# A change to a kernel

A Trainium2 kernel in raw Bass. Each change is traced through the code before it is run; then its result is given, and at the end why.

## The inputs

From the reference program:

~~~python
kernel_name = 'mk_vit_tower_cls_d1_tok_img256_r4_c111fc'
~~~

The reference program's inputs, by name, type and shape:

~~~text
x: float32 [128, 64, 64, 3]
cls_tok: float32 [1, 1, 64]
L0_tok_fc0_w: float32 [3, 32]
L0_tok_fc0_b: float32 [32]
L0_tok_ln0_g: float32 [32]
L0_tok_ln0_b: float32 [32]
L0_tok_w1r: float32 [4, 32, 32, 12, 12]
L0_tok_w1i: float32 [4, 32, 32, 12, 12]
L0_tok_w2r: float32 [4, 32, 32, 12, 12]
L0_tok_w2i: float32 [4, 32, 32, 12, 12]
L0_tok_conv_w: float32 [4, 32, 32]
L0_tok_conv_b: float32 [4, 32]
L0_tok_ln_g: float32 [4, 32]
L0_tok_ln_b: float32 [4, 32]
L0_tok_fc1_w: float32 [32, 128]
L0_tok_fc1_b: float32 [128]
L0_tok_fc2_w: float32 [128, 64]
L0_tok_fc2_b: float32 [64]
L0_tok_fc3_w: float32 [64, 1]
L0_tok_fc3_b: float32 [1]
L0_attn_W_xproj: float32 [64, 64]
L0_attn_W_xbproj: float32 [16, 64]
L0_attn_W_dt: float32 [64, 16]
L0_attn_b_dt: float32 [64]
L0_attn_A_log: float32 [64, 16]
L0_attn_D_skip: float32 [64]
L0_attn_W_out: float32 [64, 64]
L0_ffn_ln1_w: float32 [64]
L0_ffn_ln2_w: float32 [64]
L0_ffn_wq: float32 [64, 64]
L0_ffn_wk: float32 [32, 64]
L0_ffn_wv: float32 [32, 64]
L0_ffn_wo: float32 [64, 64]
L0_ffn_router_w: float32 [8, 64]
L0_ffn_w1: float32 [8, 170, 64]
L0_ffn_w2: float32 [8, 64, 170]
L0_ffn_w3: float32 [8, 170, 64]
~~~

## The kernel

This version passes the check below. Parts that the changes do not touch are left out, as marked.

~~~python
from contextlib import ExitStack
import concourse.bass as bass
import numpy as np
from concourse import mybir
F32 = mybir.dt.float32
ACT = mybir.ActivationFunctionType
ALU = mybir.AluOpType
AX = mybir.AxisListType
NI = 128
S = 64
C = 32
LAYERS = 4
# ... lines 13 to 16 left out
PX = 2048
CH = 512
# ... lines 19 to 36 left out
    ga = np.kron(np.eye(2), bx.T)
# ... lines 38 to 72 left out
def build_tokenizer(nc, io, place, h0, debug=None):
    pairs = NI // 2
    halves = pairs // 2
    with ExitStack() as ctx:
        def sb(name, shape):
            return ctx.enter_context(nc.sbuf_tensor("sb_" + name, shape, F32))
        def sem(name):
            return ctx.enter_context(nc.semaphore(name))
        table = sb("table", [128, max(p[2] for p in place.values())])
        def const(name):
            r, a, b = place[name]
            return table[0:r, a:b]
# ... lines 85 to 100 left out
        ones = sb("ones", [128, 128])
        gain = sb("gain", [128, 1])
# ... lines 103 to 108 stand in the diff
        fc3_bias = sb("fc3_bias", [128, 1])
        act_in = [sb(f"act_in{p}", [128, PX]) for p in range(2)]
        z_in = [sb(f"z_in{p}", [4 * B24, 2 * 8 * T26]) for p in range(2)]
        v_sb = sb("v_sb", [116, 1024])
        zeros = sb("zeros", [128, CH])
        square = [sb(f"square{p}", [128, 16 * (C + 1)]) for p in range(2)]
# ... lines 115 to 118 left out
        act_px = [sb(f"act_px{p}", [128, CH]) for p in range(2)]
        minus_half = sb("minus_half", [128, 16])
        unit = [sb(f"unit{p}", [128, CH]) for p in range(2)]
        act_out = [sb(f"act_out{p}", [128, PX]) for p in range(2)]
        pix = [sb(f"pix{p}", [128, PX]) for p in range(2)]
        f1_sb = sb("f1_sb", [128, 32 * T26])
# ... lines 125 to 132 stand in the diff
        w_mix = [sb(f"w_mix{p}", [128, NK * MODE]) for p in range(2)]
# ... lines 134 to 136 left out
        H = [ctx.enter_context(nc.psum_tensor(f"H{j}", [128, CH], F32)) for j in range(4)]
        TC = ctx.enter_context(nc.psum_tensor("TC", [128, CH], F32))
        TP = ctx.enter_context(nc.psum_tensor("TP", [128, CH], F32))
        M = [ctx.enter_context(nc.psum_tensor(f"M{j}", [128, CH], F32)) for j in range(2)]
        table_in = sem("table_in")
        param_in = sem("param_in")
        layer_in = sem("layer_in")
# ... lines 144 to 148 left out
        zl = [sem(f"z_loaded{p}") for p in range(2)]
        st_a = [sem(f"act_stored{p}") for p in range(2)]
        st_x = [sem(f"f2_stored{p}") for p in range(2)]
        st_h = [sem(f"head_stored{p}") for p in range(2)]
        a_done = sem("stepA_done")
        v_ready = sem("v_ready")
# ... lines 155 to 158 left out
        unit_ready = sem("unit_ready")
        tc_ready = sem("tc_ready")
        act_ready = sem("act_ready")
# ... lines 162 to 180 left out
        fc1_done = sem("fc1_done")
        fc1_act = sem("fc1_act")
# ... lines 183 to 197 stand in the diff
            if first:
                at_least(e, h_ready, 8 * P + 4 * p - 4)
                e.dma_start(image_in[p][:, :], images[n]).then_inc(ld[p], 16)
                return
            at_least(e, h_ready, 8 * P + 4 * p - 4)
            e.dma_start(act_in[p][:, :], act_d[n]).then_inc(ld[p], 16)
            for i in range(2):
                e.dma_start(z_in[p][:, :].rearrange("q (g i m) -> q i g m", g=8, i=2)[:, i],
# ... lines 206 to 213 stand in the diff
            e.wait_ge(f2_ready, 2 * P + p + 1)
# ... lines 215 to 221 stand in the diff
            return (g0 + j - lag, 1 - p, j - lag + 4) if back else None
        def pe_mid(e, P, p, front, back, first, layer):
            it = 2 * P + p
            g0 = 4 * it
            def inverse_x():
                e.wait_ge(ld[p] if first else zl[p], 16 * (P + 1) if first else 32 * (P - halves + 1))
                at_least(e, f1_ready, 2 * (it - 1))
                gb = const("gb").rearrange("q (h t n) -> q t h n", h=2, t=2)
# ... lines 230 to 240 left out
            def conv(j):
                if j == 0:
                    e.wait_ge(ld[p], 16 * (P + 1))
                    e.wait_ge(y_s, 48 * (layer + 1))
                at_least(e, unit_ready, g0 + j - 3)
                for u in range(4):
                    b = 4 * j + u
                    e.matmul(H[j][:, 128 * u:128 * u + 128], act_in[p][:, 128 * b:128 * b + 128],
                             conv_block[:, :], start=(u == 0), stop=False, skip_group_check=True)
            def inverse_y(j):
                if j == 0:
                    e.wait_ge(v_ready, 2 * it + 2)
                if first:
                    at_least(e, unit_ready, g0 + j - 3)
                    e.matmul(H[j][:, :], image_t[:, 128 * (j // 2):128 * (j // 2) + 128],
                             fc0_block[:, 512 * (j % 2):512 * (j % 2) + 512],
                             start=True, stop=True).then_inc(h_ready, 1)
                    return
                at = 64 * (j % 2)
                e.matmul(H[j][:, :], const("ga")[at:at + 52, :], v_sb[at:at + 52, CH * (j // 2):CH * (j // 2) + CH],
                         start=False, stop=True, skip_group_check=True).then_inc(h_ready, 1)
            def to_channels(c, q, k):
                e.wait_ge(px_ready, c + 1)
                at_least(e, act_ready, c)
                for u in range(4):
                    mm = e.transpose(TC[:, 128 * u:128 * u + 128], act_px[k % 2][:, 128 * u:128 * u + 128],
                                     const("ident"))
                mm.then_inc(tc_ready, 1)
# ... lines 269 to 306 left out
            def squares(j):
                e.wait_ge(h_ready, g0 + j + 1)
                at_least(e, var_ready, g0 + j - 1)
                e.activation(square[j % 2][:, :].rearrange("p (y c) -> p y c", c=C + 1)[:, :, 0:C],
                             H[j][:, :].rearrange("p (y c) -> p y c", c=C), ACT.Square,
                             scale=float(C) ** -0.5).then_inc(sq_ready, 1)
            def gelus(c, q, k):
                e.wait_ge(affine_ready, c + 1)
                at_least(e, tc_ready, c - 1)
                e.activation(act_px[k % 2][:, :], unit[k % 2][:, :], gelu).then_inc(px_ready, 1)
                if k == 0:
                    at_least(e, f1_done, 2 * (it - 1))
                dst = pix[q][:, :].rearrange("p (c x) -> p c x", c=16)[:, :, 32 * k:32 * k + 32]
                e.activation(dst, unit[k % 2][:, :].rearrange("p (x c) -> p c x", c=16), gelu).then_inc(pix_ready, 1)
            def channels_out(c, q, k):
                e.wait_ge(tc_ready, c + 1)
                if k == 0:
                    at_least(e, st_a[q], 16 * P)
                e.activation(act_out[q][:, 512 * k:512 * k + 512], TC[:, :], ACT.Copy).then_inc(act_ready, 1)
# ... lines 326 to 350 left out
        def dve_mid(e, P, p, front, back, first):
            it = 2 * P + p
            g0 = 4 * it
            def variance(j):
                e.wait_ge(sq_ready, g0 + j + 1)
                e.tensor_reduce(var[j][:, :], square[j % 2][:, :].rearrange("p (y c) -> p y c", c=C + 1), AX.X,
                                ALU.add).then_inc(var_ready, 1)
            def normal(c, k):
                rows = unit[k % 2][:, :].rearrange("p (y c) -> p y c", c=C)
                e.wait_ge(rstd_ready, c + 1)
                at_least(e, pix_ready, c - 1)
                e.tensor_tensor(rows, H[k][:, :].rearrange("p (y c) -> p y c", c=C),
                                rstd[k][:, :].unsqueeze(2).to_broadcast([128, 16, C]), ALU.mult).then_inc(unit_ready, 1)
                e.wait_ge(unit_ready, c + 1)
                e.tensor_tensor(rows, rows, gain_row[:, :].unsqueeze(1).to_broadcast([128, 16, C]),
                                ALU.mult).then_inc(scaled, 1)
                e.wait_ge(scaled, c + 1)
                e.tensor_tensor(rows, rows, shift_row[:, :].unsqueeze(1).to_broadcast([128, 16, C]),
                                ALU.add).then_inc(affine_ready, 1)
# ... lines 370 to 376 left out
            for j in range(4):
                if front and j == 2:
                    normal(g0, 0)
                if front and j % 2 == 0:
                    variance(j)
                    variance(j + 1)
                if front and j == 3:
# ... lines 384 to 569 stand in the diff
                return
# ... lines 571 to 591 stand in the diff
        def sp_mix_load(e, m, p, layer):
            q, ky = 2 * m + p, 2 * m + p
            if not (isinstance(m, int) and m == 0):
# ... lines 595 to 689 left out
        def dve_layer(e, n):
# ... lines 691 to 695 left out
            e.tensor_copy(conv_col[:, :], TP[:, 0:C]).then_inc(conv_set, 1)
            e.wait_ge(conv_set, 4 * n + 3)
            e.tensor_tensor(conv_block[:, :].rearrange("p (g o) -> p g o", g=4),
                            const("maskc").rearrange("p (g o) -> p g o", g=4),
                            conv_col[:, :].unsqueeze(1).to_broadcast([128, 4, C]), ALU.mult).then_inc(conv_set, 1)
        def pe_layer(e, n):
# ... lines 702 to 717 stand in the diff
            fori = e.Fori
            e.dma_start(table[:, :], io["tables"]).then_inc(table_in, 16)
            e.dma_start(fc0_rows[0:3, :], io["fc0_w"]).then_inc(param_in, 16)
            e.dma_start(fc0_rows[3:4, :], io["fc0_b"].unsqueeze(0)).then_inc(param_in, 16)
            e.wait_ge(set_up, 5)
            for g in range(4):
                e.dma_start(fc1_rep[32 * g:32 * g + 32, :], io["fc1_w"]).then_inc(param_in, 16)
# ... lines 725 to 762 left out
            def layer_body(layer, last):
# ... lines 764 to 770 left out
                one_pass(False, last, halves * (layer + 1))
            one_pass(True, False, 0)
            with fori(0, LAYERS - 1) as layer:
# ... lines 774 to 780 stand in the diff
            e.wait_ge(table_in, 16)
            e.wait_ge(set_up, 5)
            for bank in (*M, TP):
# ... lines 784 to 796 stand in the diff
                with fori(1, NY // 2 - 1) as m:
                    for p in range(2):
                        pe_mix(e, m, p, layer, True)
# ... lines 800 to 808 stand in the diff
        @block.scalar
        def _(e):
            fori = e.Fori
# ... lines 812 to 819 stand in the diff
                with fori(1, NY // 2) as m:
                    for p in range(2):
                        act_mix(e, m, p, layer)
# ... lines 823 to 829 stand in the diff
        @block.vector
        def _(e):
            fori = e.Fori
# ... lines 833 to 840 left out
            e.tensor_reduce(fc0_mean[:, :], fc0_rows[:, :], AX.X, ALU.add).then_inc(set_up, 1)
            e.wait_ge(set_up, 4)
            e.scalar_tensor_tensor(out=fc0_center[:, :], in0=fc0_mean[:, 0:1].to_broadcast([4, C]), scalar=-1.0 / C,
                                   in1=fc0_rows[:, :], op0=ALU.mult, op1=ALU.add).then_inc(set_up, 1)
            e.wait_ge(prep_pe, 1)
            e.tensor_copy(fc0_rep[:, :], TP[0:97, 0:C]).then_inc(set_up, 1)
            e.wait_ge(set_up, 6)
# ... lines 848 to 858 stand in the diff
                    if more:
                        dve_center(e, m + 1, 0, layer)
                    dve_mix(e, m, 1, layer)
                dve_center(e, 0, 0, layer)
                two_ky(0, True)
                with fori(1, NY // 2 - 1) as m:
# ... lines 865 to 872 stand in the diff
        @block.gpsimd
        def _(e):
# ... lines 875 to 886 stand in the diff
R = 16
NH, HD, NKV = 4, 16, 2
NE = 8
HID = 170
PARTS = 3
HP = -(-HID // PARTS)
Q = 4
GI = 2 * Q
TOK = Q * T
# ... lines 896 to 909 left out
    t["heads"] = np.tile(np.kron(np.eye(NH), np.ones((HD, 1))), (2, 1)) * HD ** -0.5
# ... lines 911 to 915 left out
    at, place, cols = 0, {}, []
# ... lines 917 to 961 left out
        rows = np.zeros((NE, PARTS * HP, D), np.float32)
        rows[:, :HID] = w
        rows = rows.reshape(NE, PARTS, HP, D)
# ... lines 965 to 975 left out
def build_block(nc, io, tplace, wplace, eplace, h0, out):
    groups = NI // GI
    with ExitStack() as ctx:
        def sb(name, shape):
            return ctx.enter_context(nc.sbuf_tensor("blk_" + name, shape, F32))
        def sem(name):
            return ctx.enter_context(nc.semaphore("b_" + name))
# ... lines 983 to 985 left out
        def const(name):
            r, a, b = tplace[name]
            return tables[0:r, a:b]
        def wt(name):
            r, a, b = wplace[name]
            return weights[0:r, a:b]
# ... lines 992 to 998 left out
        wk_rot = sb("wk_rot", [128, 128])
# ... lines 1000 to 1006 stand in the diff
        log = sb("log", [128, TOK])
# ... lines 1008 to 1024 left out
        h1 = sb("h1", [128, TOK])
# ... lines 1026 to 1034 left out
        v_sb = sb("v", [T, GI * D])
# ... lines 1036 to 1042 left out
        st = [sb(f"st{k}", [T, GI]) for k in range(6)]
        silu = [sb(f"silu{p}", [2 * HP, TOK]) for p in range(2)]
        hid = [[sb(f"hid{p}{k}", [2 * HP, TOK]) for k in range(PARTS)] for p in range(2)]
        acc = sb("acc", [T, GI * D])
        part = sb("part", [T, GI * D])
        res = sb("res", [128, TOK])
# ... lines 1049 to 1055 stand in the diff
            p_turned=GI, p_copied=GI, yv=1, y_norm=1, y_turned=1, y_copied=1, wo=1, x2=1, router=1, gate=21,
            gate_exp=1, up=PARTS * NE, silu=PARTS * NE, hidden=PARTS * NE, down=NE, gated=NE, summed=NE - 1, residual=1, res_turned=1,
            fin=1)
        sig = {name: sem(name) for name in PER}
        loaded = sem("weights_loaded")
        experts_in = sem("experts_loaded")
        rows_in = sem("rows_in")
        stored = sem("stored")
        prep = sem("prepared")
        prep_pe = sem("prepared_pe")
        prep_act = sem("prepared_act")
        def wait(e, name, g, c=None):
            e.wait_ge(sig[name], PER[name] * g + (PER[name] if c is None else c))
# ... lines 1069 to 1075 stand in the diff
        @block.sync
        def _(e):
# ... lines 1078 to 1094 stand in the diff
            e.wait_ge(stored, 16 * groups)
        SLOTS = PARTS * (NE + 1)
# ... lines 1097 to 1105 left out
        def _(e):
            e.wait_ge(loaded, 32)
            e.matmul(B[0][:, 0:128], wt("wxr"), wt("wdt"), start=True, stop=True)
# ... lines 1109 to 1115 stand in the diff
                wait(e, "square", g, SQUARED[k] + 1)
                e.matmul(B[2][:, 0:TOK], const("mean"), sqr[:, :], start=True, stop=True).then_inc(sig["variance"], 1)
            def experts_slot(g, n):
                x, k = n // PARTS, n % PARTS
                if x < NE:
# ... lines 1121 to 1125 left out
                    one, two = pair_of(n)
# ... lines 1127 to 1142 left out
                if n == SLOTS - 1:
                    wait(e, "gated", g)
                    for q in range(Q):
                        mm = e.matmul(B[7][0:T, 128 * q:128 * q + 128], res[:, T * q:T * q + T], const("ident"),
# ... lines 1147 to 1158 stand in the diff
                e.matmul(B[0][:, 0:TOK], w_delta[:, :], xn[:, :], start=True, stop=True)
                e.matmul(B[1][:, 0:TOK], w_delta_b[:, :], xf[:, :], start=True, stop=True)
                e.matmul(B[2][:, 0:TOK], wt("wx"), xn[:, :], start=True, stop=True).then_inc(sig["proj"], 1)
                wait(e, "bc", g)
                def spread(row, bank):
# ... lines 1164 to 1319 left out
        def _(e):
            e.wait_ge(prep_pe, 1)
            for k, w in enumerate((w_delta, w_delta_b, wq_rot, wk_rot)):
                e.tensor_copy(w[:, :], B[k][:, 0:128]).then_inc(prep, 1)
            e.tensor_scalar(wskip[:, :], wt("wout"), wt("d_skip"), None, ALU.mult).then_inc(prep, 1)
            e.wait_ge(prep_act, 1)
            e.tensor_scalar(neg_a[:, :], neg_a[:, :], -1.0, None, ALU.mult).then_inc(prep, 1)
            for row in range(3 * NS):
                cp = e.tensor_copy(select[:, 128 * row:128 * row + 128].rearrange("p (i d) -> p i d", i=2),
# ... lines 1329 to 1334 stand in the diff
                    e.tensor_tensor(cen[:, :], src[:, :], B[1][:, 0:TOK], ALU.subtract).then_inc(sig["cen"], 1)
                    src = cen
                if k == 2:
                    e.tensor_tensor(y1[:, :], rs[:, :], rs[:, :], ALU.mult).then_inc(sig["ratio"], 1)
                    wait(e, "ratio", g, 1)
                    e.tensor_tensor(y1[:, :], y1[:, :], B[2][:, 0:TOK], ALU.mult).then_inc(sig["ratio"], 1)
                    wait(e, "ratio", g, 2)
                    e.tensor_scalar(ve[:, :], y1[:, :], eps, None, ALU.add).then_inc(sig["var_eps"], 1)
                else:
                    wait(e, "variance", g, SQUARED[k] + 1)
                    e.tensor_scalar(ve[:, :], B[2][:, 0:TOK], eps, None, ALU.add).then_inc(sig["var_eps"], 1)
                wait(e, "guess", g, k + 1)
                e.tensor_tensor(y1[:, :], y0[:, :], y0[:, :], ALU.mult).then_inc(sig["newton"], 1)
                wait(e, "newton", g, 3 * k + 1)
                e.tensor_tensor(rs[:, :], y1[:, :], ve[:, :], ALU.mult).then_inc(sig["newton"], 1)
                wait(e, "newton", g, 3 * k + 2)
                e.tensor_scalar(y1[:, :], rs[:, :], -0.5, 1.5, ALU.mult, ALU.add).then_inc(sig["newton"], 1)
                wait(e, "newton", g, 3 * k + 3)
                e.tensor_tensor(rs[:, :], y1[:, :], y0[:, :], ALU.mult).then_inc(sig["scale"], 1)
# ... lines 1354 to 1374 left out
            def experts_slot(g, n):
# ... lines 1376 to 1378 left out
                if x < NE:
                    wait(e, "silu", g, n + 1)
                    e.tensor_tensor(hid[x % 2][k][:, :], silu[n % 2][:, :], B[pair_of(n)[1]][0:2 * HP, 0:TOK],
                                    ALU.mult).then_inc(sig["hidden"], 1)
                if n == SLOTS - 1:
                    gated(g, NE - 1)
                    wait(e, "res_turned", g)
                    if isinstance(g, int) and g > 0:
# ... lines 1387 to 1398 stand in the diff
                wait(e, "soft_mag", g)
                for k in range(2):
                    e.tensor_scalar(pos[k][:, :], B[k][:, 0:TOK], wt("b_dt"), 0.0, ALU.add, ALU.max)\
# ... lines 1402 to 1438 left out
                e.tensor_tensor(h1[:, :], h_in[:, :], B[2][:, 0:TOK], ALU.add).then_inc(sig["h1"], 1)
# ... lines 1440 to 1500 left out
                def step(ins):
                    count[0] += 1
                    ins.then_inc(sig["gate"], 1)
                    wait(e, "gate", g, count[0])
# ... lines 1505 to 1555 left out
    h0 = nc.dram_tensor("tokens", (NI, S, S), F32).ap()
# ... lines 1557 to 1581 left out
~~~

## The check

Each version is built for the chip and then run in the instruction-level simulator with its race detector on. The run must end, and the outputs must be finite and agree with the reference within bounds. A version can fail by a data race, a semaphore race, a deadlock, NaN or inf, wrong values, a read of memory that it has not written, or a refusal by the build. The simulator fills memory that was never written with NaN and refuses most reads of bytes that still belong to an earlier tile.

## Change 1, to the kernel above

~~~diff
--- before.py
+++ after.py
@@ -103,6 +103,8 @@
         shift = sb("shift", [128, 1])
         fc1_rep = sb("fc1_rep", [128, 128])
         fc1_bias = sb("fc1_bias", [128, 1])
+        fc1_scaled = sb("fc1_scaled", [128, 128])
+        fc1_shifted = sb("fc1_shifted", [128, 1])
         fc2_w = sb("fc2_w", [128, 64])
         fc2_bias = sb("fc2_bias", [128, 1])
         fc3_pad = sb("fc3_pad", [128, 32])
@@ -125,8 +127,7 @@
         f2_sb = [sb(f"f2_sb{p}", [112, 16 * T26]) for p in range(2)]
         dense1 = [sb(f"dense1_{p}", [128, CH]) for p in range(4)]
         dense2 = [sb(f"dense2_{p}", [128, CH]) for p in range(4)]
-        head_rows = sb("head_rows", [128, CH])
-        head = [sb(f"head{p}", [128, S]) for p in range(2)]
+        head_rows = [sb(f"head_rows{h}", [128, CH]) for h in range(2)]
         w_raw = [sb(f"w_raw{p}", [128, NK * C]) for p in range(2)]
         w_sum = [sb(f"w_sum{p}", [128, NK]) for p in range(2)]
         w_cen = [sb(f"w_cen{p}", [128, NK * C]) for p in range(2)]
@@ -183,15 +184,15 @@
         fc2_done = sem("fc2_done")
         fc2_act = sem("fc2_act")
         fc3_done = sem("fc3_done")
-        head_copied = sem("head_copied")
-        head_turned = sem("head_turned")
+        fold_pe = sem("fold_pe")
+        fold_set = sem("fold_set")
         head_ready = sem("head_ready")
         def at_least(eng, s, n):
             if not isinstance(n, int) or n > 0:
                 eng.wait_ge(s, n)
         images = io["x"].rearrange("(n i) h w c -> n (i h) (w c)", i=2)
         y_view = y_d.rearrange("(n i) q f -> n q i f", i=2)
-        heads = h0.rearrange("(n i) x y -> n (i x) y", i=2)
+        heads = h0.rearrange("n x y -> (n x y)").rearrange("(n h w v f) -> n h v w f", h=2, w=4, v=2, f=CH)
         x_view = x_d.rearrange("(n i) y m -> n i y m", i=2)
         GROUPS = [(0, 4), (4, 4), (8, 4), (12, 1)]
         def sp_load(e, P, p, n, first):
@@ -206,8 +207,10 @@
                             y_d[n * 2 + i].rearrange("q (g m) -> q g m", g=8)).then_inc(zl[p], 16)
         def sp_store(e, P, p, n, last):
             if last:
-                e.wait_ge(head_ready, 8 * (P - 4 * halves) + 4 * p + 4)
-                e.dma_start(heads[n], head[p][:, :]).then_inc(st_h[p], 16)
+                for half in range(2):
+                    e.wait_ge(head_ready, 2 * n + half + 1)
+                    for v in range(2):
+                        e.dma_start(heads[n][half, v], head_rows[half][v:128:32, :]).then_inc(st_h[half], 16)
                 return
             e.wait_ge(act_ready, 8 * P + 4 * p + 4)
             e.dma_start(act_d[n], act_out[p][:, :]).then_inc(st_a[p], 16)
@@ -215,7 +218,8 @@
             for i in range(2):
                 e.dma_start(x_d[n * 2 + i].rearrange("y (b m) -> (y b) m", b=4),
                             f2_sb[p][64 * i:64 * i + 48, :]).then_inc(st_x[p], 16)
-        HEAD0 = 4 * LAYERS * pairs
+        PAIRS0 = LAYERS * pairs
+        HEAD0 = 4 * PAIRS0
         def behind(g0, p, j, lag, front, back):
             if j >= lag:
                 return (g0 + j - lag, p, j - lag) if front else None
@@ -384,186 +388,203 @@
                     normal(g0 + 1, 1)
                 if back and j == 3:
                     spectrum()
-        def pe_last(e, P, p, front, back, layer):
+        FC1 = (M[0], M[1], TP, H[3])
+        def pe_last(e, P, p, front, back, back2, layer):
             it = 2 * P + p
             g0 = 4 * it
-            def bank(j):
-                return H[j % 2]
-            def inverse_x():
-                e.wait_ge(zl[p], 32 * (P - halves + 1))
+            local = it - PAIRS0
+            def inverse_x(u):
+                if u == 0:
+                    e.wait_ge(zl[p], 32 * (P - halves + 1))
+                    at_least(e, head_ready, 2 * local - 3)
+                else:
+                    e.wait_ge(v_ready, 2 * it + 1)
                 gb = const("gb").rearrange("q (h t n) -> q t h n", h=2, t=2)
-                for u in range(2):
-                    if back:
-                        e.wait_ge(fc1_act, 4 * (g0 - HEAD0 - 4) + 3 + u)
-                    for g in range(4):
-                        z = z_in[p][:, 52 * (4 * u + g):52 * (4 * u + g) + 52]
-                        for t in range(2):
-                            mm = e.matmul(M[u][64 * t:64 * t + 52, 128 * g:128 * g + 128], z, gb[:, t], start=True,
-                                          stop=True, skip_group_check=True)
-                    mm.then_inc(a_done, 1)
+                for g in range(4):
+                    z = z_in[p][:, 52 * (4 * u + g):52 * (4 * u + g) + 52]
+                    for t in range(2):
+                        mm = e.matmul(H[2][64 * t:64 * t + 52, 128 * g:128 * g + 128], z, gb[:, t], start=True,
+                                      stop=True, skip_group_check=True)
+                mm.then_inc(a_done, 1)
             def conv(j):
-                at_least(e, unit_ready, g0 + j - 1)
                 if j == 0:
                     e.wait_ge(ld[p], 16 * (P + 1))
                     e.wait_ge(y_s, 48 * (layer + 1))
+                at_least(e, unit_ready, g0 + j - 1)
                 for u in range(4):
                     b = 4 * j + u
-                    e.matmul(bank(j)[:, 128 * u:128 * u + 128], act_in[p][:, 128 * b:128 * b + 128],
+                    e.matmul(H[j % 2][:, 128 * u:128 * u + 128], act_in[p][:, 128 * b:128 * b + 128],
                              conv_block[:, :], start=(u == 0), stop=False, skip_group_check=True)
             def inverse_y(j):
                 if j == 0:
                     e.wait_ge(v_ready, 2 * it + 2)
                 at = 64 * (j % 2)
-                e.matmul(bank(j)[:, :], const("ga")[at:at + 52, :], v_sb[at:at + 52, CH * (j // 2):CH * (j // 2) + CH],
+                e.matmul(H[j % 2][:, :], const("ga")[at:at + 52, :], v_sb[at:at + 52, CH * (j // 2):CH * (j // 2) + CH],
                          start=False, stop=True, skip_group_check=True).then_inc(h_ready, 1)
-            def to_channels(c, q, k):
+            def to_channels(c, k):
                 e.wait_ge(unit_ready, c + 1)
                 at_least(e, act_ready, c)
                 for u in range(4):
                     mm = e.transpose(TC[:, 128 * u:128 * u + 128], unit[k % 2][:, 128 * u:128 * u + 128],
                                      const("ident"))
                 mm.then_inc(tc_ready, 1)
-            def dense1_of(w, c, q, k, j):
-                n = c - HEAD0
-                for v in range(2):
-                    at_least(e, fc1_act, 4 * n + 2 * w + v - 1)
-                    if w == 0 and v == 0:
-                        e.wait_ge(act_ready, c + 1)
-                        if j == 0 and front:
-                            e.wait_ge(v_ready, 2 * it + 2)
-                    at = 32 * (2 * w + v)
-                    e.matmul(M[v][:, :], fc1_rep[at:at + 32, :], act_out[q][at:at + 32, 512 * k:512 * k + 512],
+            def dense1_of(c, q, k):
+                e.wait_ge(act_ready, c + 1)
+                at_least(e, fc2_act, 2 * (c - HEAD0))
+                for r in range(4):
+                    e.matmul(FC1[r][:, :], fc1_scaled[32 * r:32 * r + 32, :],
+                             act_out[q][32 * r:32 * r + 32, 512 * k:512 * k + 512],
                              start=True, stop=True).then_inc(fc1_done, 1)
-            def dense2_of(w, c):
-                n = c - HEAD0
-                e.wait_ge(fc1_act, 4 * n + 2 * w + 2)
-                for v in range(2):
-                    mm = e.matmul((TP, H[3])[w][64 * v:64 * v + 64, :], fc2_w[:, :], dense1[2 * w + v][:, :],
-                                  start=True, stop=True, skip_group_check=True)
-                mm.then_inc(fc2_done, 1)
-            def dense3_of(c, q, k):
-                if k % 2 == 0:
-                    return
-                n = c - HEAD0
-                e.wait_ge(fc2_act, 2 * n + 2)
-                at_least(e, head_ready, n - 1)
+            def dense2_of(c):
+                for w in range(2):
+                    e.wait_ge(fc1_act, 4 * (c - HEAD0) + 2 * w + 2)
+                    for v in range(2):
+                        mm = e.matmul(FC1[w][64 * v:64 * v + 64, :], fc2_w[:, :], dense1[2 * w + v][:, :],
+                                      start=True, stop=True, skip_group_check=True)
+                    mm.then_inc(fc2_done, 1)
+            def dense3_of(c):
+                e.wait_ge(fc2_act, 2 * (c - HEAD0) + 2)
                 for w in range(4):
                     mm = e.matmul(H[2][32 * w:32 * w + 32, :], fc3_pad[:, :], dense2[w][:, :],
                                   start=True, stop=True, skip_group_check=True)
-                mm.then_inc(fc3_done, 2)
-            def turn_heads(c):
-                e.wait_ge(head_copied, c - HEAD0 + 1)
-                for u in range(4):
-                    mm = e.transpose(H[2][:, 128 * u:128 * u + 128], head_rows[:, 128 * u:128 * u + 128],
-                                     const("ident"))
-                mm.then_inc(head_turned, 2)
+                mm.then_inc(fc3_done, 1)
             if front:
-                inverse_x()
-            for j in range(4):
-                two, three, four = (behind(g0, p, j, lag, front, back) for lag in (2, 3, 4))
-                if front and j % 2 == 0:
-                    conv(j)
-                    conv(j + 1)
-                if four:
-                    dense2_of(1, four[0])
-                if three:
-                    dense1_of(0, *three, j)
-                if four:
-                    dense3_of(*four)
-                if front and j % 2 == 0:
-                    inverse_y(j)
-                    inverse_y(j + 1)
-                if three:
-                    dense1_of(1, *three, j)
-                if two:
-                    to_channels(*two)
-                if three:
-                    dense2_of(0, three[0])
-                if four and four[2] % 2:
-                    turn_heads(four[0])
-        def act_last(e, P, p, front, back):
+                inverse_x(0)
+            if back:
+                dense1_of(g0 - 4, 1 - p, 0)
+                to_channels(g0 - 3, 1)
+            if front:
+                inverse_x(1)
+            if back2:
+                if front:
+                    e.wait_ge(v_ready, 2 * it + 2)
+                else:
+                    e.wait_ge(head_ready, 2 * local - 3)
+                dense3_of(g0 - 5)
+            if back:
+                dense2_of(g0 - 4)
+            if front:
+                conv(0)
+            if back:
+                dense1_of(g0 - 3, 1 - p, 1)
+            if front:
+                conv(1)
+            if back:
+                to_channels(g0 - 2, 2)
+            if front:
+                inverse_y(0)
+                inverse_y(1)
+            if back:
+                dense2_of(g0 - 3)
+                to_channels(g0 - 1, 3)
+                dense1_of(g0 - 2, 1 - p, 2)
+                at_least(e, head_ready, 2 * local - 2)
+                dense3_of(g0 - 3)
+                dense2_of(g0 - 2)
+            if front:
+                conv(2)
+            if back:
+                dense1_of(g0 - 1, 1 - p, 3)
+            if front:
+                conv(3)
+                to_channels(g0, 0)
+                inverse_y(2)
+                inverse_y(3)
+            if back:
+                dense2_of(g0 - 1)
+            if not front:
+                e.wait_ge(head_ready, 2 * local - 1)
+                dense3_of(g0 - 1)
+        def act_last(e, P, p, front, back, back2):
             it = 2 * P + p
             g0 = 4 * it
+            def intermediate(u):
+                e.wait_ge(a_done, 2 * it + u + 1)
+                v = v_sb[:, :].rearrange("r (y g c) -> r g y c", g=8, c=4)[:, 4 * u:4 * u + 4]
+                e.activation(v, H[2][0:116, :].rearrange("r (g y c) -> r g y c", g=4, c=4),
+                             ACT.Copy).then_inc(v_ready, 1)
             def squares(j):
                 e.wait_ge(h_ready, g0 + j + 1)
                 at_least(e, var_ready, g0 + j - 1)
                 e.activation(square[j % 2][:, :].rearrange("p (y c) -> p y c", c=C + 1)[:, :, 0:C],
                              H[j % 2][:, :].rearrange("p (y c) -> p y c", c=C), ACT.Square,
                              scale=float(C) ** -0.5).then_inc(sq_ready, 1)
-            def gelus(c, q, k):
-                e.wait_ge(tc_ready, c + 1)
-                e.activation(act_out[q][:, 512 * k:512 * k + 512], TC[:, :], ACT.Identity, bias=shift[:, 0:1],
-                             scale=gain[:, 0:1]).then_inc(act_ready, 1)
-            def dense1_of(w, c):
-                n = c - HEAD0
-                for v in range(2):
-                    e.wait_ge(fc1_done, 4 * n + 2 * w + v + 1)
-                    e.activation(dense1[2 * w + v][:, :], M[v][:, :], ACT.Gelu, bias=fc1_bias[:, 0:1],
+            def dense1_of(c):
+                for r in range(4):
+                    e.wait_ge(fc1_done, 4 * (c - HEAD0) + r + 1)
+                    e.activation(dense1[r][:, :], FC1[r][:, :], ACT.Gelu, bias=fc1_shifted[:, 0:1],
                                  scale=1.0).then_inc(fc1_act, 1)
-            def dense2_of(w, c, k):
-                n = c - HEAD0
-                e.wait_ge(fc2_done, 2 * n + w + 1)
-                e.activation(dense2[2 * (k % 2) + w][:, :], (TP, H[3])[w][:, :], ACT.Gelu, bias=fc2_bias[:, 0:1],
-                             scale=1.0).then_inc(fc2_act, 1)
+            def dense2_of(c, k):
+                for w in range(2):
+                    e.wait_ge(fc2_done, 2 * (c - HEAD0) + w + 1)
+                    e.activation(dense2[2 * (k % 2) + w][:, :], FC1[w][:, :], ACT.Gelu, bias=fc2_bias[:, 0:1],
+                                 scale=1.0).then_inc(fc2_act, 1)
             if front:
-                for u in range(2):
-                    e.wait_ge(a_done, 2 * it + u + 1)
-                    v = v_sb[:, :].rearrange("r (y g c) -> r g y c", g=8, c=4)[:, 4 * u:4 * u + 4]
-                    e.activation(v, M[u][0:116, :].rearrange("r (g y c) -> r g y c", g=4, c=4),
-                                 ACT.Copy).then_inc(v_ready, 1)
-            for j in range(4):
-                two, three, four = (behind(g0, p, j, lag, front, back) for lag in (2, 3, 4))
-                if four:
-                    dense2_of(1, four[0], four[2])
-                if three:
-                    dense1_of(0, three[0])
-                if front:
-                    squares(j)
-                if three:
-                    dense1_of(1, three[0])
-                if two:
-                    gelus(*two)
-                if three:
-                    dense2_of(0, three[0], three[2])
-        def dve_last(e, P, p, front, back):
+                intermediate(0)
+            if back:
+                dense1_of(g0 - 4)
+            if front:
+                intermediate(1)
+            if back:
+                dense2_of(g0 - 4, 0)
+                dense1_of(g0 - 3)
+            if front:
+                squares(0)
+                squares(1)
+            if back:
+                dense2_of(g0 - 3, 1)
+                dense1_of(g0 - 2)
+                dense2_of(g0 - 2, 2)
+                dense1_of(g0 - 1)
+            if front:
+                squares(2)
+                squares(3)
+            if back:
+                dense2_of(g0 - 1, 3)
+        def dve_last(e, P, p, front, back, back2):
             it = 2 * P + p
             g0 = 4 * it
+            local = it - PAIRS0
             def variance(j):
                 e.wait_ge(sq_ready, g0 + j + 1)
                 e.tensor_reduce(var[j][:, :], square[j % 2][:, :].rearrange("p (y c) -> p y c", c=C + 1), AX.X,
                                 ALU.add).then_inc(var_ready, 1)
-            def normal(c, q, k):
+            def normal(c, k):
                 e.wait_ge(rstd_ready, c + 1)
                 at_least(e, tc_ready, c - 1)
                 e.tensor_tensor(unit[k % 2][:, :].rearrange("p (y c) -> p y c", c=C),
                                 H[k % 2][:, :].rearrange("p (y c) -> p y c", c=C),
                                 rstd[k][:, :].unsqueeze(2).to_broadcast([128, 16, C]), ALU.mult).then_inc(unit_ready, 1)
-            def copy_heads(c):
-                e.wait_ge(fc3_done, c - HEAD0 + 1)
-                e.tensor_copy(head_rows[:, :], H[2][:, :]).then_inc(head_copied, 2)
-            def heads_out(c, q, k):
-                e.wait_ge(head_turned, c - HEAD0 + 1)
-                if k == 1:
-                    at_least(e, st_h[q], 16 * ((P if p else P - 1) - LAYERS * halves))
-                for b in range(2):
-                    at = 16 * (k - 1 + b)
-                    out = e.tensor_scalar(
-                        head[q][:, at:at + 16].rearrange("p (u w v) -> p u w v", u=4, w=2),
-                        H[2][:, :].rearrange("p (u b w v) -> p u b w v", u=4, b=2, w=2)[:, :, b, :, 0:2],
-                        fc3_bias[:, 0:1], None, ALU.add)
-                out.then_inc(head_ready, 2)
-            for j in range(4):
-                one, four = (behind(g0, p, j, lag, front, back) for lag in (1, 4))
-                if four and four[2] % 2:
-                    copy_heads(four[0])
-                if one and j % 2 == 0:
-                    normal(*one)
-                if front:
-                    variance(j)
-                if one and j % 2:
-                    normal(*one)
-                if four and four[2] % 2:
-                    heads_out(*four)
+            def channels_out(c, q, k):
+                e.wait_ge(tc_ready, c + 1)
+                e.tensor_copy(act_out[q][:, 512 * k:512 * k + 512], TC[:, :]).then_inc(act_ready, 1)
+            def copy_heads(half, ago):
+                e.wait_ge(fc3_done, 2 * (local - ago) + half + 1)
+                at_least(e, st_h[half], 32 * (local - ago))
+                e.tensor_scalar(head_rows[half][:, :], H[2][:, :], fc3_bias[:, 0:1], None,
+                                ALU.add).then_inc(head_ready, 1)
+            if back:
+                channels_out(g0 - 3, 1 - p, 1)
+                normal(g0 - 2, 2)
+            if back2:
+                copy_heads(1, 2)
+            if back:
+                normal(g0 - 1, 3)
+                channels_out(g0 - 2, 1 - p, 2)
+            if front:
+                variance(0)
+                variance(1)
+            if back:
+                channels_out(g0 - 1, 1 - p, 3)
+                copy_heads(0, 1)
+            if front:
+                normal(g0, 0)
+                normal(g0 + 1, 1)
+                channels_out(g0, p, 0)
+                variance(2)
+                variance(3)
+            else:
+                copy_heads(1, 1)
         def pool_step(e, P, p, front):
             g0 = 8 * P + 4 * p
             if not front:
@@ -571,21 +592,6 @@
             for j in range(4):
                 e.wait_ge(var_ready, g0 + j + 1)
                 e.tensor_tensor(rstd[j][:, :], var[j][:, :], minus_half[:, :], ALU.pow).then_inc(rstd_ready, 1)
-        def pe_step(e, P, p, front, back, first, last, layer):
-            if last:
-                pe_last(e, P, p, front, back, layer)
-            else:
-                pe_mid(e, P, p, front, back, first, layer)
-        def act_step(e, P, p, front, back, first, last):
-            if last:
-                act_last(e, P, p, front, back)
-            else:
-                act_mid(e, P, p, front, back, first)
-        def dve_step(e, P, p, front, back, first, last):
-            if last:
-                dve_last(e, P, p, front, back)
-            else:
-                dve_mid(e, P, p, front, back, first)
         def since(eng, s, before, n):
             if not isinstance(n, int) or n > 0:
                 eng.wait_ge(s, before + n)
@@ -702,16 +708,24 @@
             e.wait_ge(conv_set, 4 * n + 2)
             e.matmul(TP[:, 0:C], conv_rep[:, :], const("center"), start=True, stop=True).then_inc(conv_pe, 1)
             e.wait_ge(conv_set, 4 * n + 4)
-        def whole_pass(fori, start, step, first, last):
-            peeled = 2 if first or last else 1
+        def whole_pass(fori, start, step, first):
+            peeled = 2 if first else 1
             for m in range(peeled):
-                step(start + m, 0, True, m > 0, first, last)
-                step(start + m, 1, True, True, first, last)
+                step(start + m, 0, True, m > 0, first)
+                step(start + m, 1, True, True, first)
             if halves > peeled:
                 with fori(peeled, halves) as m:
-                    step(start + m, 0, True, True, first, last)
-                    step(start + m, 1, True, True, first, last)
-            step(start + halves, 0, False, True, first, last)
+                    step(start + m, 0, True, True, first)
+                    step(start + m, 1, True, True, first)
+            step(start + halves, 0, False, True, first)
+        def last_pass(fori, step):
+            start = LAYERS * halves
+            step(start, 0, True, False, False)
+            step(start, 1, True, True, False)
+            with fori(1, halves) as m:
+                step(start + m, 0, True, True, True)
+                step(start + m, 1, True, True, True)
+            step(start + halves, 0, False, True, True)
         block = ctx.enter_context(nc.Block())
         @block.sync
         def _(e):
@@ -774,7 +788,7 @@
                 layer_body(layer, False)
             layer_body(LAYERS - 1, True)
             for p in range(2):
-                e.wait_ge(st_h[p], 16 * halves)
+                e.wait_ge(st_h[p], 32 * pairs)
         @block.tensor
         def _(e):
             fori = e.Fori
@@ -784,13 +798,18 @@
                 e.matmul(bank[:, :], zeros[:, 0:128], zeros[:, :], start=True, stop=True)
             e.matmul(TP[0:97, 0:C], const("rinp"), fc0_center[:, :], start=True, stop=True).then_inc(prep_pe, 1)
             e.wait_ge(set_up, 7)
-            whole_pass(fori, 0, lambda *at: pe_step(e, *at, None), True, False)
+            whole_pass(fori, 0, lambda *at: pe_mid(e, *at, None), True)
             def body(layer, last):
                 e.wait_ge(h_ready, 8 * halves * (layer + 1))
                 e.wait_ge(unit_ready, 8 * halves * (layer + 1))
                 e.wait_ge(act_ready, 8 * halves * (layer + 1))
                 e.wait_ge(f2_ready, 2 * halves * (layer + 1))
                 pe_layer(e, layer)
+                if last:
+                    e.wait_ge(param_in, 16 * 13)
+                    e.wait_ge(layer_in, 160 + 192 * LAYERS)
+                    e.matmul(TC[:, 0:1], fc1_rep[0:C, :], shift[0:C, 0:1], start=True, stop=True).then_inc(fold_pe, 1)
+                    e.wait_ge(fold_set, 2)
                 pe_combine(e, 0, 0, layer)
                 for p in range(2):
                     pe_mix(e, 0, p, layer, True)
@@ -800,9 +819,9 @@
                 for p in range(2):
                     pe_mix(e, NY // 2 - 1, p, layer, p == 0)
                 if last:
-                    e.wait_ge(param_in, 16 * 13)
-                whole_pass(fori, halves * (layer + 1),
-                           lambda *at: pe_step(e, *at, layer), False, last)
+                    last_pass(fori, lambda *at: pe_last(e, *at, layer))
+                else:
+                    whole_pass(fori, halves * (layer + 1), lambda *at: pe_mid(e, *at, layer), False)
             with fori(0, LAYERS - 1) as layer:
                 body(layer, False)
             body(LAYERS - 1, True)
@@ -812,8 +831,7 @@
             e.preload_act_table_set("gelu_and_others")
             e.wait_ge(layer_in, 160)
             e.wait_ge(set_up, 3)
-            step = lambda *at: act_step(e, *at)
-            whole_pass(fori, 0, step, True, False)
+            whole_pass(fori, 0, lambda *at: act_mid(e, *at), True)
             def body(layer, last):
                 for p in range(2):
                     act_mix(e, 0, p, layer)
@@ -823,7 +841,10 @@
                 e.wait_ge(layer_in, 160 + 192 * (layer + 1))
                 if last:
                     e.wait_ge(param_in, 16 * 13)
-                whole_pass(fori, halves * (layer + 1), step, False, last)
+                    e.wait_ge(fold_set, 2)
+                    last_pass(fori, lambda *at: act_last(e, *at))
+                else:
+                    whole_pass(fori, halves * (layer + 1), lambda *at: act_mid(e, *at), False)
             with fori(0, LAYERS - 1) as layer:
                 body(layer, False)
             body(LAYERS - 1, True)
@@ -848,11 +869,15 @@
             e.tensor_tensor(fc0_block[:, :].rearrange("p (y c) -> p y c", c=C),
                             const("maski").unsqueeze(2).to_broadcast([97, 32, C]),
                             fc0_rep[:, :].unsqueeze(1).to_broadcast([97, 32, C]), ALU.mult).then_inc(set_up, 1)
-            step = lambda *at: dve_step(e, *at)
             e.wait_ge(layer_in, 160)
-            whole_pass(fori, 0, step, True, False)
+            whole_pass(fori, 0, lambda *at: dve_mid(e, *at), True)
             def body(layer, last):
                 dve_layer(e, layer)
+                if last:
+                    e.wait_ge(param_in, 16 * 13)
+                    e.tensor_scalar(fc1_scaled[:, :], fc1_rep[:, :], gain[:, 0:1], None, ALU.mult).then_inc(fold_set, 1)
+                    e.wait_ge(fold_pe, 1)
+                    e.tensor_tensor(fc1_shifted[:, :], TC[:, 0:1], fc1_bias[:, :], ALU.add).then_inc(fold_set, 1)
                 def two_ky(m, more):
                     dve_center(e, m, 1, layer)
                     dve_mix(e, m, 0, layer)
@@ -865,8 +890,9 @@
                     two_ky(m, True)
                 two_ky(NY // 2 - 1, False)
                 if last:
-                    e.wait_ge(param_in, 16 * 13)
-                whole_pass(fori, halves * (layer + 1), step, False, last)
+                    last_pass(fori, lambda *at: dve_last(e, *at))
+                else:
+                    whole_pass(fori, halves * (layer + 1), lambda *at: dve_mid(e, *at), False)
             with fori(0, LAYERS - 1) as layer:
                 body(layer, False)
             body(LAYERS - 1, True)
@@ -875,12 +901,10 @@
             fori = e.Fori
             e.wait_ge(set_up, 7)
             step = lambda P, p, front, *at: pool_step(e, P, p, front)
-            whole_pass(fori, 0, step, True, False)
-            def body(layer, last):
-                whole_pass(fori, halves * (layer + 1), step, False, last)
+            whole_pass(fori, 0, step, True)
             with fori(0, LAYERS - 1) as layer:
-                body(layer, False)
-            body(LAYERS - 1, True)
+                whole_pass(fori, halves * (layer + 1), step, False)
+            last_pass(fori, step)
 T = S + 1
 D = S
 NS = 16
@@ -1000,7 +1024,6 @@
         wskip = sb("wskip", [128, 128])
         neg_a = sb("neg_a", [128, NS])
         select = sb("select", [128, 3 * NS * 128])
-        rows = sb("rows", [S, GI * D])
         h_in = sb("h_in", [128, TOK])
         cen = sb("cen", [128, TOK])
         sqr = sb("sqr", [128, TOK])
@@ -1049,7 +1072,7 @@
         fin = sb("fin", [T, GI * D])
         B = [ctx.enter_context(nc.psum_tensor(f"bank{j}", [128, 512], F32)) for j in range(8)]
         PER = dict(
-            rows_t=1, h_in=2, mean=2, cen=2, square=3, variance=3, ratio=2, var_eps=4, log=4, guess=4, newton=12, scale=4,
+            mean=2, cen=2, square=3, variance=3, ratio=2, var_eps=4, log=4, guess=4, newton=12, scale=4,
             normed=4, flipped=1, proj=1, soft_mag=2, soft_exp=2, soft_log=2, soft_pos=2, delta=2, du=2, bc=1,
             decay=NS, reset=1, bcast=NS, drive=NS, input=NS, scan=1, c_cast=NS, read=NS, added=NS - 1, scan_out=1, h1=1,
             qk=1, v=1, v_copied=1, rope=6, q_image=2, kx=Q, scores=GI, masked=GI, peak=2, shifted=2, expd=2, total=2, recip=1,
@@ -1069,7 +1092,7 @@
         SQUARED = (0, 1, None, 2)
         def by_token(ap):
             return ap.rearrange("p (q t) -> p q t", t=T)
-        h0_rows = h0.rearrange("(g m) x y -> g x m y", m=GI)
+        h0_rows = h0.rearrange("n x y -> (n x y)").rearrange("(g q a w u i x) -> g a u i w q x", q=Q, a=4, w=4, u=4, i=2, x=S)
         out_rows = out.rearrange("(g m) t d -> g t m d", m=GI)
         IMAGES = [(q, i) for q in range(Q) for i in range(2)]
         block = ctx.enter_context(nc.Block())
@@ -1078,17 +1101,21 @@
             e.dma_start(tables[:, :], io["block_tables"]).then_inc(loaded, 16)
             e.dma_start(weights[:, :], io["block_weights"]).then_inc(loaded, 16)
             def load(g):
-                e.dma_start(rows[:, :].rearrange("x (m y) -> x m y", m=GI), h0_rows[g]).then_inc(rows_in, 16)
+                for i in range(2):
+                    for a in range(4):
+                        for u in range(4):
+                            at = D * i + 16 * a + 4 * u
+                            e.dma_start(by_token(h_in[at:at + 4, :])[:, :, 1:T], h0_rows[g][a, u, i]).then_inc(rows_in, 16)
             def store(g):
                 wait(e, "fin", g)
                 e.dma_start(out_rows[g], fin[:, :].rearrange("t (m d) -> t m d", m=GI)).then_inc(stored, 16)
             load(0)
             e.dma_start(experts[:, :], io["expert_weights"]).then_inc(experts_in, 16)
-            wait(e, "rows_t", 0)
+            wait(e, "h1", 0)
             load(1)
             with e.Fori(1, groups - 1) as g:
                 store(g - 1)
-                e.wait_ge(stored, 16 * g)
+                wait(e, "h1", g)
                 load(g + 1)
             store(groups - 2)
             store(groups - 1)
@@ -1109,7 +1136,7 @@
             e.matmul(B[1][:, 0:128], wt("wxb"), wt("wdt"), start=True, stop=True)
             e.matmul(B[2][:, 0:128], wt("wq"), const("rot"), start=True, stop=True)
             e.matmul(B[3][:, 0:128], wt("wk"), const("rot"), start=True, stop=True).then_inc(prep_pe, 1)
-            e.wait_ge(prep, 7)
+            e.wait_ge(prep, 8)
             def norm(g, k, centred, src):
                 if centred:
                     e.matmul(B[1][:, 0:TOK], const("mean"), src[:, :], start=True, stop=True).then_inc(sig["mean"], 1)
@@ -1147,12 +1174,7 @@
                                       start=True, stop=True, skip_group_check=True)
                     mm.then_inc(sig["res_turned"], 1)
             def scan_phase(g, before):
-                e.wait_ge(rows_in, 16 * (g + 1))
-                for q in range(Q):
-                    mm = e.matmul(B[0][:, T * q + 1:T * q + T], rows[:, 128 * q:128 * q + 128],
-                                  const("ident")[0:S, 0:S], start=True, stop=True, skip_group_check=True)
-                mm.then_inc(sig["rows_t"], 1)
-                wait(e, "h_in", g)
+                e.wait_ge(rows_in, 512 * (g + 1))
                 norm(g, 0, True, h_in)
                 wait(e, "normed", g, 1)
                 wait(e, "flipped", g)
@@ -1329,6 +1351,8 @@
                                    const("ident").rearrange("p (i d) -> p i d", i=2)[:, :, row:row + 1]
                                    .to_broadcast([128, 2, D]))
             cp.then_inc(prep, 1)
+            e.tensor_copy(by_token(h_in[:, :])[:, :, 0:1], wt("cls").unsqueeze(1).to_broadcast([128, Q, 1]))\
+                .then_inc(prep, 1)
             def norm(g, k, src, dst, eps, weight):
                 if k < 2:
                     wait(e, "mean", g, k + 1)
@@ -1387,12 +1411,6 @@
                         e.wait_ge(stored, 16 * g)
                     e.tensor_tensor(fin[:, :], acc[:, :], B[7][0:T, :], ALU.add).then_inc(sig["fin"], 1)
             def scan_phase(g, before):
-                wait(e, "rows_t", g)
-                e.tensor_copy(by_token(h_in[:, :])[:, :, 1:T], by_token(B[0][:, 0:TOK])[:, :, 1:T])\
-                    .then_inc(sig["h_in"], 1)
-                e.tensor_copy(by_token(h_in[:, :])[:, :, 0:1], wt("cls").unsqueeze(1).to_broadcast([128, Q, 1]))\
-                    .then_inc(sig["h_in"], 1)
-                wait(e, "h_in", g)
                 norm(g, 0, h_in, xn, EPS, None)
                 wait(e, "normed", g, 1)
                 e.tensor_copy(by_token(xf[:, :]), by_token(xn[:, :])[:, :, ::-1]).then_inc(sig["flipped"], 1)
~~~

### Trace

1. Hunks in order.
 - SBUF: `fc1_scaled` and `fc1_shifted` are added, `head` is removed, `head_rows` is doubled.
 - Semaphores `fold_pe`/`fold_set` replace `head_copied`/`head_turned`.
 - The `heads` view of DRAM `h0` is new, and `sp_store` now issues four DMAs per pair.
 - `pe_last`, `act_last` and `dve_last` are rewritten over H[0..3], M[0..1], TP and TC. The step wrappers are removed and `last_pass` is added.
 - The final wait on `st_h` becomes `32 * pairs`. The fold runs in PE and DVE, and ACT waits for it.
 - Block: `rows`, `rows_t` and sig `h_in` are removed. 32 DMAs write `h_in` directly, the cls column is set once, and `prep` goes to 8.

2. Does the DRAM layout agree on both sides? TC partition 32r+c, column 128u+64i+x holds y = 16k+4u+r. With r = 2w+v, dense3 puts it in row 32(2b+w)+v, where k = 2·half+b. The store writes order (n, half, 2b+w, v, f), with f = (u,i,x). The block reads "(g q a w u i x)", where a = (half,b) = k and w = (w,v) = r. The partition is 64i+16a+4u+r = 64i+y and the column is x+1. The removed transpose produced exactly that. Sizes: 16·512·64 = 524288 = 128·4096, and one g is 32768 elements = 8 images. The old reader pattern "(u b w v)" confirms the row mapping.

3. Store counts. Each half gets 2 DMAs of 16, so 32 per pair. `copy_heads` waits `st_h[half]` ≥ 32(local-ago), every earlier store of that buffer. The end wait 32·64 = 2048 matches. `head_ready` after pair n, half h is 2n+h+1, as `sp_store` asks. The old wait equalled 4n+4, so n is the local pair. `fc3_bias` used to add to rows (i x), so it is one value on all partitions.

4. Bank H[2] at step L.
 - `inverse_x(0)` waits `head_ready` 2L-3, the copy of pair L-2 half 0 made in step L-1.
 - `inverse_x(1)` waits `v_ready` 2it+1. `dense3_of(g0-5)` waits `v_ready` 2it+2, and its copy raises `head_ready` to 2L-2.
 - `dense3_of(g0-3)` waits for that value; its copy gives 2L-1.
 - L=1 has no back2, but `inverse_y(0)` has waited `v_ready` 2it+2 before `dense3_of(g0-3)`.
 - L=0 skips negative waits. L=2 waits for 1 and `st_h` ≥ 0.
 - Step 64 waits 125, 126, 127 and ends at 128 copies.
 ACT reads partitions 52..63 of H[2], which inverse_x does not write. The mid pass filled H[2] on all 128 partitions, and dense3 fills all four 32-row strips, so the data is finite. Those rows of `v_sb` are not in `at:at + 52`.

5. FC1 banks. `dense1_of(c)` waits `fc2_act` 2(c-HEAD0), so all earlier ACT reads are complete. `dense2_of` w=0 overwrites M[0] after `fc1_act` 4n+2, and w=1 overwrites M[1] after 4n+4. Dense3 of one half precedes the dense2 matmul whose activation rewrites `dense2[0]`. The `dense1` buffers are rewritten only after `fc1_done`, behind the previous dense2 in PE order; the Trainium skill's page on TensorE says matmuls complete in program order. The row tiles of dense1 go to four different banks.

6. H[0]/H[1]. `conv(j)` waits `unit_ready` g0+j-1, so chunk g0+j-2 has been normalised. Nothing else starts a group in these banks between conv and inverse_y. `unit[k%2]` is rewritten after `tc_ready` c-1, the transpose of c-2. TC is rewritten after `act_ready` c. `act_out` two pairs later is written behind a `tc_ready` that PE raises after the old dense1.

7. A cycle among engines in a middle step? PE: x0, d1(-4), t(-3), x1, d3(-5), d2(-4), conv0, d1(-3), conv1, y0, y1, d2(-3), t(-2), t(-1), d1(-2), d3(-3), d2(-2), conv2, d1(-1), conv3, t(0), y2, y3, d2(-1).
 - ACT `intermediate(1)` needs only x1. `squares(1)` needs `var_ready` g0, from the previous step.
 - conv0 needs `normal(g0-2)`, behind channels_out(g0-3) from t(-3). conv1 needs `normal(g0-1)`, behind the copy of d3(-5), already issued.
 - t(-1) needs channels_out(g0-2), from t(-2). conv2 and conv3 need normal(g0) and normal(g0+1), behind copy_heads(0,1), which d3(-3) feeds.
 - channels_out(g0) needs t(0), and variance(2) needs y2 afterwards.
 No cycle. L=0 and step 64 reduce the same list; in step 64 the final copy precedes nothing PE still needs.

8. SP order: half 1 of pair n is now copied in step n+2, whose inverse_x waits for that step's z load. If SP stored pair n before loading n+2, this would stall. The order in `one_pass` is in lines left out. The printed load wait allows prefetch after step n (`h_ready` 4(n+1)), but it does not settle the order, so this remains a risk.

9. Fold. DVE multiplies `fc1_rep` by `gain`, PE puts fc1ᵀ·shift into TC[:,0:1], and DVE adds `fc1_bias`: W(g·x+s)+b is preserved. TC is free, since PE waited for `act_ready`. PE and ACT wait `fold_set` 2. One PSUM input to tensor_tensor is legal. PE waits `layer_in` 928 before the mix. DVE prints no such wait, nor does its mid pass, which reads the layer's gain_row, so the wait would have to lie in the hidden part of `dve_layer`. The order of SP's layer loads is also left out.

10. Block. PE waits `rows_in` 512(g+1): 32·16 fits. DVE reads `h_in` only after "mean", which follows PE's `rows_in` and `prep` 8 waits (4+1+1+1+1 = 8). The cls copy follows `prep_pe`, which follows `loaded`, and uses column 0 only; the DMAs use 1:T. `load(g+1)` waits `h1` of g, after the residual read of `h_in`. The removed `stored` wait on SP is covered by `e.wait_ge(stored, 16 * g)` before `fin` is written. The store/load order still needs fin(g-1), then h1(g), with no dependence on g+1.

11. Call shapes: the lambdas pass five values, matching `pe_mid`, `act_mid`, `dve_mid` and the last functions plus `layer`. SBUF grows by about 2 KiB in the tokenizer; the total cannot be formed.

12. Every printed path closes, so a pass is forecast. The riskiest access is H[2], shared by inverse_x and dense3; `at_least(e, head_ready, 2 * local - 3)` and the `v_ready` waits close it. The residual risk is a deadlock from the unseen SP order, with the fold's layer wait second.

Verdict before the run: it passes the check (chance of passing: 68 in 100).

### Result

The version failed with a data race.

~~~text
RaceCondition: Single-core race (core 0)
WRITE(blk_fin) without proper synchronization with prior op READ(blk_fin) that updates b_stored to 16, but this WRITE only waited on b_stored >= 0. The prior op is SDMA packets on HWDGE queue of SP (qSPDynamicHW) engines 0,1,2,3,4,5,6,7,8,9,10,11,12 (#2139 on engine 0).
Prior Instruction I-6168 :  SP DMACopy out=[dt.float32@out_0_dram_set:R[SP_tmp_6166][[64, 65], [4160, 8], [1, 64]], R64[SP_bcreg1_lo:SP_bcreg1_hi]] in=[dt.float32@blk_fin_set:[[512, 65], [64, 8], [1, 64]], R64[SP_bcreg1_lo:SP_bcreg1_hi]] queue=qSPDynamicHW mode=Copy oob_is_err=True cce_op=AluOpType.bypass single_packet=False ant_dge_precooked=True  update:S[b_stored]+=16
Current Instruction I-8439 : DVE TensorTensor wait:S[b_res_turned]>=R[DVE_DVE___fori_8074_i_snap_8077] out=[dt.float32@blk_fin_set:[[512, 65], [1, 512]]] in=[dt.float32@blk_acc_set:[[512, 65], [1, 512]], dt.float32@bank7_set:[[512, 65], [1, 512]]] op=AluOpType.add  update:S[b_fin]++1
~~~

## Trying a fix

The prior read is SP's store of `blk_fin`, raising `b_stored` to 16; the current write is DVE's add into `fin`, with only `b_stored` >= 0 behind it. Its `b_res_turned` threshold is a register, so `g` is not an int there and `if isinstance(g, int) and g > 0:` emits no wait. Step 10 counted that wait as present. Before the change, SP's `e.wait_ge(stored, 16 * g)` preceded `load(g + 1)`, whose arrival likely ordered the overlapped `fin` of group g. Replacing it with `wait(e, "h1", g)` cut that path: h1 says nothing of a store. The write of `fin` for group g needs g stores finished, 16g. Waiting at the write supplies this in every iteration and leaves the new load schedule alone; `fin` has no other printed writer.

~~~diff
--- before.py
+++ after.py
@@ -1408,5 +1408,5 @@
                     gated(g, NE - 1)
                     wait(e, "res_turned", g)
-                    if isinstance(g, int) and g > 0:
+                    if not isinstance(g, int) or g > 0:
                         e.wait_ge(stored, 16 * g)
                     e.tensor_tensor(fin[:, :], acc[:, :], B[7][0:T, :], ALU.add).then_inc(sig["fin"], 1)
~~~

DVE now waits for `stored` 16g before every looped write of `fin`. SP issues store(g-1) before it waits for h1 of g, so no cycle is visible; store(g) follows fin(g), hence its increment follows the wait. Group 0 in a loop waits for 0. No space is added. The remaining risks are one more register expression on DVE, a left-out loop order, or a later race that this one hid. Chance of passing: 86 in 100.

The patched version passed the check.

The pass confirms that waiting on `stored` at the looped write of `fin` closes the reported race; the patched version was not run on a chip. The patch cures the fault and adds only the order that `fin` needs, so the new load schedule stays. SP's `e.wait_ge(stored, 16 * g)` before `load(g + 1)` would likely be another place. That the old chain ran through the load's arrival rests partly on left-out lines, as the cause's "likely" says.

## Why change 1 failed

A compute engine may rewrite a DMA's source buffer only after it knows the DMA's reads complete; the DMA's full completion count shows that once it has reached the engine, directly or through a chain of waits. The rule comes from the message, and the Trainium skill's DMA page agrees. Before the change the chain likely ran from SP's wait through `rows_in` and PE to DVE. By that page's rule each load, with four partitions, uses at most four engines, while the message lists thirteen for the store, so the arrival of the new loads cannot order all of the store's reads. A chip could therefore store overwritten rows, though almost a group of work lies between (not run).

The trace in hindsight. Step 10 went wrong over the removed `stored` wait. Asking what the guard yields for a loop register would have shown that DVE has no such wait there. It would also have shown that the removed SP line was the loop's only printed wait on `stored`.

Step 12 consequently ranked H[2] as the riskiest access and left `fin` out. Step 8's open deadlock over SP's order did not occur in the patched version, and the patch leaves the tokenizer untouched. The counts in step 10, 32 loads per group and `prep` 8, recount correctly.

Step 7 also lists PE's order wrongly: it puts t(-2) after d2(-3), but the code has `to_channels(g0 - 2, 2)` right after `conv(1)`, before `inverse_y(0)`. This has no part in the failure: that transpose needs `normal(g0 - 2)`, which `conv(0)` has already waited for, and `channels_out(g0 - 3)`, which DVE issues before it.

To carry over. When a change removes a semaphore wait inside a `Fori`, check that the wait said to replace it is really emitted for a register index: a guard such as `isinstance(g, int)` drops it there. An engine's rewrite of a DMA's source buffer needs the DMA's reads known complete to that engine; that DMA's full completion count shows it once it has reached the engine, directly or through a chain of waits.
